# A change to a kernel

A Trainium2 kernel in Tile. Each change is traced through the code before it is run; then its result is given, and at the end why.

## The inputs

The reference program's inputs, by name, type and shape:

~~~text
x: float32 [32, 64, 256]
ctx_2048: float32 [32, 64, 256]
mask_BxS2_bk0: bool [32, 64]
L0_attn_Wq: float32 [256, 256]
L0_attn_bq: float32 [256]
L0_attn_Wk: float32 [256, 64]
L0_attn_bk: float32 [64]
L0_attn_Wv: float32 [256, 64]
L0_attn_bv: float32 [64]
L0_attn_Wo: float32 [256, 256]
L0_attn_bo: float32 [256]
L0_attn_alpha: float32 [16]
L0_xattn_gamma: float32 []
L0_ffn_Wr: float32 [8, 256]
L0_ffn_Wg: float32 [8, 176, 256]
L0_ffn_Wu: float32 [8, 176, 256]
L0_ffn_Wd: float32 [8, 256, 176]
L0_ffn_Wsg: float32 [352, 256]
L0_ffn_Wsu: float32 [352, 256]
L0_ffn_Wsd: float32 [256, 352]
L1_attn_W_in: float32 [1288, 256]
L1_attn_conv_w: float32 [768, 4]
L1_attn_conv_b: float32 [768]
L1_attn_dt_bias: float32 [8]
L1_attn_A_log: float32 [8]
L1_attn_D: float32 [8]
L1_attn_norm_weight: float32 [512]
L1_attn_W_out: float32 [256, 512]
L1_xattn_norm_w: float32 [256]
L1_xattn_wq: float32 [256, 256]
L1_xattn_wk: float32 [256, 256]
L1_xattn_wv: float32 [256, 256]
L1_xattn_wo: float32 [256, 256]
L1_xattn_wg: float32 [256, 256]
L1_ffn_gate_w: float32 [8, 256]
L1_ffn_w1: float32 [704, 256]
L1_ffn_w3: float32 [704, 256]
L1_ffn_w2: float32 [256, 704]
L1_ffn_a1: float32 [8, 16, 256]
L1_ffn_b1: float32 [8, 704, 16]
L1_ffn_a3: float32 [8, 16, 256]
L1_ffn_b3: float32 [8, 704, 16]
L1_ffn_a2: float32 [8, 16, 704]
L1_ffn_b2: float32 [8, 256, 16]
~~~

## The kernel

This version passes the check below. Parts that the changes do not touch are left out, as marked.

~~~python
import math
from contextlib import ExitStack, nullcontext
import numpy as np
import concourse.bass as bass
import concourse.tile as tile
from concourse import mybir
from concourse._compat import with_exitstack
F32 = mybir.dt.float32
F32R = mybir.dt.float32r
U8 = mybir.dt.uint8
I32 = mybir.dt.int32
AF = mybir.ActivationFunctionType
ALU = mybir.AluOpType
AX = mybir.AxisListType
PSUM = bass.MemoryType.PSUM
DRAM = bass.MemoryType.DRAM
MUL, ADD, SUB, MAX, MIN = ALU.mult, ALU.add, ALU.subtract, ALU.max, ALU.min
P = 128
B, S, D = 32, 64, 256
NT = B * S // P
NB = 4
TPB = NT // NB
BT = TPB * P
NEG = -1.0e30
LN_EPS = 1e-5
E0, F0, FS0 = 8, 176, 352
EF = E0 * F0
FT = EF + FS0
NSC = (FS0 + P - 1) // P
NS = (2 * NT * P + E0 * (P - 1)) // P
HF = F0 // 2
F1 = 704
NF1 = (F1 + P - 1) // P
_OFF, C_W = {}, 0
for _n, _w in (
    ("cos", 16), ("sin", 8), ("nsin", 8), ("caus", 64), ("hm", 8), ("gm", 4), ("ones2", 32),
    ("tri", 64), ("after", P), ("id", P), ("lt", 64), ("selA", P), ("selB", P),
    ("mA", 1), ("mB", 1), ("jm", 4), ("two", P), ("ahead", 64), ("selb", P),
):
    _OFF[_n] = (C_W, C_W + _w)
    C_W += _w
def _bc(ap, axis, n):
    ap = ap.unsqueeze(axis)
# ... lines 44 to 76 stand in the diff
R3 = 1, 5, 11, 12, 13, 14, 15
A3P = 2
NR5 = 2
D6 = 2
@with_exitstack
def decoder_kernel(ctx: ExitStack, tc: tile.TileContext, a, out):
    nc = tc.nc
    mm = nc.tensor.matmul
    tt = nc.vector.tensor_tensor
    gtt = nc.gpsimd.tensor_tensor
    const = ctx.enter_context(tc.tile_pool(name="const", bufs=1))
    res = ctx.enter_context(tc.tile_pool(name="res", bufs=1))
    sm = ctx.enter_context(tc.tile_pool(name="sm", bufs=3))
    dram = ctx.enter_context(tc.tile_pool(name="dram", bufs=1, space=DRAM))
    banks = {}
    def use_psum(phase, name, **bufs):
        banks.clear()
        for tag, n in bufs.items():
            banks[tag] = phase.enter_context(
                tc.tile_pool(name=f"{name}{tag}", bufs=n, space=PSUM)
            )
    def ps1(name, tag="s"):
        return banks[tag].tile([P, 512], F32, tag=tag, name=name)
    def ps2(name, tag="d"):
        return banks[tag].tile([P, 2, 512], F32, tag=tag, name=name)
    def split(hi, lo, src, hi_engine=nc.gpsimd, lo_engine=nc.gpsimd):
        if hi_engine is nc.scalar:
            nc.scalar.copy(hi, src)
        else:
            hi_engine.tensor_copy(hi, src)
        lo_engine.tensor_tensor(lo, src, hi, SUB)
    def fetch(parts, src, stage, lo_engine=nc.gpsimd, scale=None):
        shape = list(src.shape)
        s = stage[0:shape[0], 0:int(np.prod(shape[1:]))]
        if len(shape) == 3:
            s = s.rearrange("p (k n) -> p k n", k=shape[1])
        nc.sync.dma_start(out=s, in_=src)
        if scale is not None:
            scale(s)
        split(*parts, s, nc.scalar, lo_engine)
    def mm3(o, terms, start=True, stop=True, again=False):
        n = len(terms)
        for k, ((lh, ll), (rh, rl)) in enumerate(terms):
            for f, (x, y) in enumerate(((ll, rh), (lh, rl), (lh, rh))):
                mm(
# ... lines 122 to 130 left out
    def rsqrt_of(dst, src, eps, scale=1.0):
        nc.scalar.activation(dst, src, AF.Ln, bias=eps, scale=scale)
        nc.scalar.activation(dst, dst, AF.Exp, scale=-0.5)
# ... lines 134 to 136 left out
    K = {n: cst[:, lo:hi] for n, (lo, hi) in _OFF.items()}
    ident, hmask, tri = K["id"], K["hm"], K["tri"]
    def exact(pool, n):
        t = pool.tile([P, P], F32R, name=n + "r")
        nc.scalar.copy(t, K[n])
        return t
    def spread(name, w, pool):
        n = a[w].shape[0]
# ... lines 145 to 154 left out
    xTh = [res.tile([P, 2, BT], F32R, name=f"xTh{i}") for i in range(NB)]
    xTl = [res.tile([P, 2, BT], F32R, name=f"xTl{i}") for i in range(NB)]
    def xT_of(blk, k, s=slice(None)):
        return xTh[blk][:, k, s], xTl[blk][:, k, s]
    def halves(w, *idx):
        return w[0][idx], w[1][idx]
    def ln_stats(t, mv):
        st = sm.tile([P, 6], F32, name="ln_st")
        nc.vector.bn_stats(st, t)
        nc.vector.bn_aggr(mv, st)
    def ln_apply(i, t, mean, rstd):
        nc.vector.tensor_scalar(xt[i], t, mean, rstd, SUB, MUL)
    def transpose_x(i):
        blk, j = divmod(i, TPB)
# ... lines 169 to 176 left out
        tt(xTl[blk][:, :, j * P:(j + 1) * P], v, h, SUB)
    def layernorm(i, t, transposed=True, on_act=False):
        mv = sm.tile([P, 2], F32, name="ln_mv")
        ln_stats(t, mv)
        yield
        rs = sm.tile([P, 1], F32, name="ln_rs")
        rsqrt_of(rs, mv[:, 1:2], eps_ln)
        yield
        if on_act:
            nm = sm.tile([P, 1], F32, name="ln_nm")
# ... lines 187 to 191 left out
        if transposed:
            yield
            yield from transpose_x(i)
    def rsqrt_newton(dst, v, n):
        half = sm.tile([P, n], I32, name="rq_half")
        nc.vector.tensor_scalar(half, v.bitcast(I32), 1, None, ALU.arith_shift_right)
        nc.vector.tensor_scalar(dst.bitcast(I32), half, -1.0, float(0x5F3759DF), MUL, ADD)
        u = sm.tile([P, n], F32, name="rq_u")
        for _ in range(3):
            nc.vector.scalar_tensor_tensor(u, dst, -0.5, dst, MUL, MUL)
            tt(u, u, v, MUL)
            last = nc.vector.scalar_tensor_tensor(dst, u, 1.5, dst, ADD, MUL)
        return last
    def layernorm_block(blk, ts, transposed=True, order=None):
        mv = sm.tile([P, TPB, 2], F32, name="ln_mv4")
        with tc.issue_after(order.pop()) if order else nullcontext():
# ... lines 208 to 210 left out
        rs = sm.tile([P, TPB], F32, name="ln_rs4")
        v = sm.tile([P, TPB], F32, name="ln_v4")
        nc.vector.tensor_scalar(v, mv[:, :, 1], LN_EPS, None, ADD)
        last = rsqrt_newton(rs, v, TPB)
        if order is not None:
            order.append(last.ins)
        for j in range(TPB):
            ln_apply(blk * TPB + j, ts[j], mv[:, j, 0:1], rs[:, j:j + 1])
            yield
            if transposed:
                yield from transpose_x(blk * TPB + j)
    def ranks(pool, scratch, sc, n):
        gt, eq = scratch.rearrange("p (a n e j) -> a p n e j", a=2, e=8, j=8)
        of_j = _bc(sc, 2, 8)
        of_e = _bc(sc, 3, 8)
        tt(gt, of_j, of_e, ALU.is_gt)
        tt(eq, of_j, of_e, ALU.is_equal)
        tt(eq, eq, _bc(K["lt"].rearrange("p (e j) -> p e j", e=8), 1, n), MUL)
        tt(gt, gt, eq, ADD)
        rk = pool.tile([P, n, 8], F32, name="rk")
        nc.vector.tensor_reduce(rk, gt, AX.X, ADD)
        return rk
    def router_logits(pool, stage, blk, wr):
        pl = ps1("pl")
        mm3(pl[0:8, :], [(halves(wr, slice(None), k), xT_of(blk, k)) for k in range(2)])
        lt = stage()[0:8]
        nc.scalar.copy(lt, pl[0:8, :])
        yield
        pt = ps1("plt")
        for j in range(TPB):
            nc.tensor.transpose(pt[:, 8 * j:8 * j + 8], lt[:, j * P:(j + 1) * P], ident[0:8, 0:8])
        lg = pool.tile([P, TPB, 8], F32, name="lg")
        nc.vector.tensor_copy(lg, pt[:, 0:8 * TPB].rearrange("p (j e) -> p j e", e=8))
        yield
        return lg
# ... lines 246 to 257 stand in the diff
        cms.append(pool.tile([P, 2, 4, 4, 32], F32, name=f"cm{n}", bufs=1))
        xss.append(pool.tile([P, 4, D], F32R, name=f"xs{n}", bufs=1))
    def init2(n):
        cp, cm, xs = cps[n], cms[n], xss[n]
        nc.gpsimd.memset(xs[96:128].bitcast(F32), 0.0)
        nc.gpsimd.memset(cm, 0.0)
        for j in range(4):
            c = (24 + j) % 27
            nc.gpsimd.memset(cm[:, :, :, j, c:c + 1], 1.0)
        yield
        for j in range(4):
            nc.gpsimd.memset(cp[0:96, :, j].bitcast(F32), 0.0)
            yield
        for j in range(4):
            nc.vector.tensor_copy(
                cp[96:128, :, j], _bc(_bc(K["jm"][96:128, j:j + 1], 1, 4), 3, D)[:, :, 0]
            )
            yield
    def copy2(n):
        nc.sync.dma_start(out=xss[n][96:128].bitcast(F32), in_=xss[0][96:128].bitcast(F32))
        nc.sync.dma_start(out=cms[n], in_=cms[0])
        nc.sync.dma_start(out=cps[n].bitcast(F32), in_=cps[0].bitcast(F32))
    dcs = [dram.tile([P, 8, 3, D], F32, name=f"dc{n}") for n in range(2)]
    def stack_context(pool, n, dq):
        parts = [pool.tile([P, D], F32R, name=f"c{k}", bufs=1) for k in "hl"]
        fetch(
            parts,
            a["ctx"][n * 1024:(n + 1) * 1024, :]
            .rearrange("(p d) q -> p d q", d=8)[:, dq, :],
            pool.tile([P, D], F32, name="cn", bufs=1),
        )
        for c, v in enumerate((parts[0], parts[0], parts[1])):
            nc.sync.dma_start(out=dcs[n][:, dq, c, :], in_=v.bitcast(F32))
    def rows2(i, pool):
        xh, xl = (pool.tile([P, D], F32R, name="x2" + k, tag="c" + k, bufs=1) for k in "hl")
        split(xh, xl, xt[i], nc.scalar)
        dx = dram.tile([P, 3, D], F32, name=f"dx{i}")
        nc.sync.dma_start(out=dx[:, 0:3:2, :], in_=_bc(xh.bitcast(F32), 1, 2))
        nc.sync.dma_start(out=dx[:, 1, :], in_=xl.bitcast(F32))
        nc.sync.dma_start(
            out=xss[i % NR][0:96].bitcast(F32), in_=dx.rearrange("(a r) c q -> (r c) a q", a=4)
# ... lines 299 to 304 stand in the diff
                out=cp[24 * j:24 * j + 24, :, j].bitcast(F32),
                in_=dcs[n][16 * t:16 * t + 16]
                .rearrange("(a j) d c q -> j (d c) a q", j=4)[j],
            )
        cT = w2p.tile([P, 2, P], F32, name="cT")
        nc.sync.dma_start(
            out=cT,
            in_=a["ctxT"].rearrange("(k p) t -> p k t", p=P)[:, :, i * P:(i + 1) * P],
        )
        for j in range(4):
            nc.gpsimd.tensor_copy(
# ... lines 316 to 326 stand in the diff
            h = w0p.tile([P, 2, n], F32R, name=name + "h")
            lo = w0p.tile([P, 2, n], F32R, name=name + "l")
            for k in range(2):
                fetch((h[:, k], lo[:, k]), src[:, k, :], stage(), lo_engine)
            return h, lo
        def load_xT(blk, at, n, lo_engine):
            f = slice(at, at + n)
            parts = xTh[blk][:, :, f], xTl[blk][:, :, f]
            fetch(
                parts,
                a["xT"].rearrange("(k p) t -> p k t", p=P)[:, :, blk * BT + at:blk * BT + at + n],
                stage(), lo_engine,
# ... lines 339 to 343 left out
        bias = w0p.tile([P, 640], F32R, name="bias")
        nc.gpsimd.memset(bias.bitcast(F32), 0.0)
        for f in (slice(0, 384), slice(384, 640)):
            b0 = stage()[0:1, 0:f.stop - f.start]
            nc.sync.dma_start(out=b0, in_=a["L0_bias"][:, f])
            split(bias[0:1, f], bias[32:33, f], b0, nc.scalar, nc.vector)
        two, idr = exact(w0p, "two"), exact(w0p, "id")
        alpha = spread("alpha", "L0_alpha", w0p)
        load_xT(0, P, P, nc.vector)
        load_x(0)
        caus = w0p.tile([P, 8, S], F32R, name="caus")
        nc.gpsimd.tensor_copy(caus, _bc(K["caus"], 1, 8))
# ... lines 356 to 362 stand in the diff
            nc.gpsimd.memset(t, 0.0)
            vbd.append(t)
        def prepare():
            for i in range(2, TPB):
                load_x(i)
            yield
            for blk in range(1, NB):
                for at in range(0, BT, 2 * P):
                    load_xT(blk, at, 2 * P, nc.vector)
                for i in range(blk * TPB, (blk + 1) * TPB):
# ... lines 373 to 392 stand in the diff
            blk, j = divmod(i, TPB)
            s = slice(j * P, (j + 1) * P)
            pq = ps1("pq")
            mm(pq[:, 0:384], lhsT=two, rhs=bias[:, 0:384], start=True, stop=False)
            mm3(
                pq[:, 0:384], [(xT_of(blk, k, s), halves(wqkv, slice(None), k)) for k in range(2)],
                start=False,
            )
            yield
            vb = [vbd[(2 * i + b) % NV] for b in range(2)]
# ... lines 403 to 412 left out
            rn = sm.tile([P, 20], F32, name="rn")
            nc.vector.tensor_reduce(rn, sq, AX.X, ADD)
            nc.vector.tensor_scalar(rn, rn, 1e-18, None, MAX)
            yield
            nc.scalar.activation(rn, rn, AF.Ln)
            nc.scalar.activation(rn, rn, AF.Exp, scale=0.5)
            yield
            nc.vector.tensor_scalar(rn, rn, 1e-6, None, ADD)
            nc.vector.reciprocal(rn, rn)
            tt(rn[:, 0:16], rn[:, 0:16], alpha, MUL)
            qk = wk.tile([P, 20, 16], F32, name="qk")
            tt(qk, pq[:, 0:320].rearrange("p (h d) -> p h d", d=16), _bc(rn, 2, 16), MUL)
            yield
            ro = wk.tile([P, 20, 16], F32, name="ro")
            tt(ro, qk, _bc(K["cos"], 1, 20), MUL)
            cr = wk.tile([P, 20, 8, 2], F32, name="cr", tag="scr")
            pair = qk.rearrange("p h (d two) -> p h d two", two=2)
            gtt(cr[:, :, :, 0], pair[:, :, :, 1], _bc(K["nsin"], 1, 20), MUL)
            gtt(cr[:, :, :, 1], pair[:, :, :, 0], _bc(K["sin"], 1, 20), MUL)
            yield
            tt(ro, ro, cr.rearrange("p h d two -> p h (d two)"), ADD)
# ... lines 434 to 437 left out
            kv = _bc(ro[:, 16:20, :].rearrange("p g d -> p (g d)"), 1, 2)
# ... lines 439 to 441 left out
            gtt(kx[:, 1], kv, kx[:, 0], SUB)
            gtt(qx[:, :, 1], qv, qx[:, :, 0], SUB)
# ... lines 444 to 465 left out
            gtt(
                kbd.rearrange("p v b g s -> p (v b) g s"),
                _bc(kT.rearrange("p (v s) -> p v s", s=S), 2, 4),
                _bc(_bc(K["gm"], 1, 4), 3, S), MUL,
# ... lines 470 to 472 left out
            for b in range(2):
                psc = ps1("psc")
                mm(psc, lhsT=idr, rhs=caus.rearrange("p h s -> p (h s)"), start=True, stop=False)
                for p in range(2):
                    for v in range(2):
                        mm(
# ... lines 479 to 483 left out
                sc.append(psc.rearrange("p (h s) -> p h s", s=S))
            yield
            pr = wk.tile([P, 2, 8, S], F32, name="pr")
            mx = sm.tile([P, 2, 8], F32, name="mx")
            for b in range(2):
                nc.vector.tensor_reduce(mx[:, b], sc[b], AX.X, MAX)
                tt(pr[:, b], sc[b], _bc(mx[:, b], 2, S), SUB)
            yield
            nc.scalar.activation(pr, pr, AF.Exp)
            yield
            ppt = []
            for b in range(2):
                ppt.append(ps1("ppt"))
# ... lines 497 to 508 left out
            for b in range(2):
                for c in range(4):
                    mm(
# ... lines 512 to 514 left out
            for c in range(4):
                mm(
                    pav[32 * c:32 * c + 32, 256:512],
                    lhsT=K["ones2"], rhs=prT[:, :, c, :], start=True, stop=True,
# ... lines 519 to 522 left out
            nc.scalar.activation(R, R, AF.Exp, scale=-1.0)
# ... lines 524 to 534 left out
            nc.scalar.copy(yh, yf)
            yield
            gtt(yl, yf, yh, SUB)
            yield
            po = ps1("po")
            mm(po[:, 0:D], lhsT=two, rhs=bias[:, 384:640], start=True, stop=False)
            mm3(po[:, 0:D], [
                ((yh[:, n, :], yl[:, n, :]), halves(wo0, slice(None), n)) for n in range(2)
            ], start=False)
            yield
# ... lines 545 to 716 stand in the diff
            for g in range(4):
                for h in range(0, 4, 2):
                    for c in range(2):
                        pS = ps1("pS", "sS")
                        mm(
                            pS, lhsT=xs[0:96, g, c * P:(c + 1) * P],
                            rhs=cp[0:96, g, h:h + 2, :].rearrange("p h q -> p (h q)"),
                            start=True, stop=True,
                        )
                        nc.vector.tensor_reduce(
                            nm[:, c, g, h:h + 2], pS.rearrange("p (h l) -> p h l", h=2),
                            AX.X, MAX, negate=True,
                        )
                    yield
            nmx = wk2.tile([P, 2, 4, 4, 2], F32R, name="nmx")
# ... lines 732 to 738 left out
            ms = wk2.tile([32, D], F32, name="ms", bufs=1)
# ... lines 740 to 744 left out
            for _ in range(G2[1]):
                yield
            pw = ps1("pw", "sW")
            def weigh(es, j):
                for k in range(2):
                    for g in range(4):
                        mm(
# ... lines 752 to 755 left out
            before = None
            for j in range(4):
                es = []
                for g in range(4):
                    pT = ps1("pT", "sT")
                    for k in range(2):
                        mm(
# ... lines 763 to 766 left out
                    e = wk2.tile([P, 2, D], F32, name="e", bufs=NE)
                    nc.scalar.activation(e.rearrange("p k f -> p (k f)"), pT, AF.Exp, scale=isq)
                    es.append(e)
                    if g % 2:
                        yield
                if before is not None:
                    weigh(*before)
                before = (es, j)
            weigh(*before)
            done2.add(i)
            if i + NR < NT:
                ctx2(i + NR)
            ab = wk2.tile([P, 2, D], F32, name="ab")
# ... lines 780 to 782 left out
            for n in range(2):
                mm(pD[:, 0:D], lhsT=K[("selA", "selB")[n]], rhs=ab[:, n], start=n == 0, stop=n == 1)
            rd = wk2.tile([P, D], F32, name="rd", bufs=1)
            nc.scalar.activation(rd, pD[:, 0:D], AF.Ln)
            nc.scalar.activation(rd, rd, AF.Exp, scale=-1.0)
            u = wk2.tile([P, D], F32, name="u2", bufs=1)
            tt(u, pD[:, 0:D], rd, MUL)
            nc.vector.scalar_tensor_tensor(rd, u, 2.0, rd, SUB, MUL)
            o = wk2.tile([P, D], F32, name="o2")
            gtt(o, ab[:, 1], K["mB"].to_broadcast([P, D]), MUL)
            gtt(ab[:, 0], ab[:, 0], K["mA"].to_broadcast([P, D]), MUL)
            gtt(o, o, ab[:, 0], ADD)
            yield
            gtt(o, o, rd, MUL)
            if X2 == 0:
                yield
                nc.vector.scalar_tensor_tensor(xt[i], o, ngamma, xt[i], MUL, ADD)
            else:
                gtt(o, o, ngamma.to_broadcast([P, D]), MUL)
                gtt(xt[i], o, xt[i], ADD)
                yield
            for _ in layernorm(i, xt[i], on_act=X2 == 2):
                yield
# ... lines 806 to 820 stand in the diff
    with ExitStack() as phase:
        w3p = phase.enter_context(tc.tile_pool(name="w3p", bufs=1))
        wk = phase.enter_context(tc.tile_pool(name="p3", bufs=2))
        use_psum(phase, "p3", sA=3, sG=3, s=2)
        gu = [[
            cp.rearrange("p a j q -> p (a j q)")[:, 0:E0 * 2 * F0]
            .rearrange("p (e f) -> p e f", e=E0) for cp in cps[0:2]
        ], both(w3p, "gu1", E0, 2 * F0)]
        wd = [both(w3p, f"wd{c}", E0, D, rows=HF) for c in range(2)]
        def rest3():
            for k in range(2):
                for n, w in enumerate("gu"):
                    src = a[f"L0_{w}"][k * P:(k + 1) * P, 0:EF].rearrange("p (e f) -> p e f", e=E0)
                    for e in (slice(0, 4), slice(4, 8)):
                        fetch(
                            halves(gu[k], slice(None), e, slice(n * F0, (n + 1) * F0)),
                            src[:, e], stage3(),
                        )
                        yield
            src = a["L0_d"][0:EF].rearrange("(e c p) n -> p c e n", c=2, p=HF)
            for c in range(2):
                for e in range(0, E0, 2):
                    e = slice(e, e + 2)
                    fetch(halves(wd[c], slice(None), e), src[:, c, e], stage3(), nc.vector)
                    yield
        begun = set()
        def shared3(blk):
            acc = [ps1("acc3", "sA") for _ in range(2)]
            late = []
            def down(c, m, h):
                for n in range(2):
                    f = slice(n * P, (n + 1) * P)
                    mm3(
                        acc[n], [(halves(w3[c][1], slice(0, m), f), h)],
                        start=c == 0, stop=c == NSC - 1,
                    )
            for c in range(NSC):
                m = size3(c)
                pg = []
                for w in range(2):
                    pg.append(ps1("pg3", "sG"))
                    mm3(pg[w][0:m], [
                        (halves(w3[c][0], slice(None), w, k), xT_of(blk, k)) for k in range(2)
# ... lines 864 to 866 left out
                begun.add(blk)
                sg = wk.tile([P, BT], F32, name="sg")
                nc.scalar.activation(sg[0:m], pg[0][0:m], AF.Silu)
                h = wk.tile([P, BT], F32, name="h")
                tt(h[0:m], pg[1][0:m], sg[0:m], MUL)
                hx = [wk.tile([P, BT], F32R, name=f"h{n}") for n in "hl"]
# ... lines 873 to 876 left out
                late.append((c, m, (hx[0][0:m], hx[1][0:m])))
                if len(late) > 1:
                    down(*late.pop(0))
# ... lines 880 to 882 left out
            dT = [wk.tile([P, BT], F32, name="dT", tag="h") for _ in range(2)]
            for n in range(2):
                nc.scalar.copy(dT[n], acc[n])
            for j in range(TPB):
# ... lines 887 to 892 left out
                tt(t, pt[:, 0:D], t, ADD)
            yield
        words = []
        def slot3(t):
            g = wk.tile([P, D + 1], F32, name="g3", bufs=4)
            nc.gpsimd.indirect_dma_start(
                out=g, out_offset=None, in_=xd,
                in_offset=bass.IndirectOffsetOnAxis(ap=e3["tok"][:, t:t + 1], axis=0),
            )
            if not words:
                words.extend(
                    nc.tensor.value_load(e3["words"][0:1, n:n + 1], min_val=0, max_val=2 ** 24 - 1)
                    for n in range(5)
                )
            e = nc.tensor.compute_val(words[t // 8] // 8 ** (t % 8) % 8)
# ... lines 908 to 912 left out
            xs = [wk.tile([P, 2, P], F32R, name=f"xg{n}") for n in "hl"]
# ... lines 914 to 933 left out
            hs = [wk.tile([HF, 2, P], F32R, name=f"hs{n}") for n in "hl"]
# ... lines 935 to 948 left out
        for _ in rest3():
            pass
        def routing():
            n = 0
            for _ in router3(wk, lambda: wk.tile([P, BT], F32, name="sg"), NB - 1):
# ... lines 954 to 966 left out
        _interleave([slot3(t) for t in range(NS)], W3)
        _interleave([shared3(blk) for blk in range(H3, NB)], 2)
# ... lines 969 to 977 left out
    def load6(c, pool, stage):
# ... lines 979 to 984 left out
        for n in range(2):
            src = a["L1_w13"][n].rearrange("(k p) n -> p k n", p=P)[:, :, f]
            fetch(halves(w13, slice(None), slice(None), n), src, stage(), eng)
            yield
        for n in range(2):
# ... lines 990 to 992 left out
            at = slice(m * n % P, m * n % P + m)
# ... lines 994 to 996 left out
        for w, src in (a2, a["L1_a2"][f, :]), (w2, a["L1_w2"][f, :]):
# ... lines 998 to 1004 left out
    def start6():
        blocks4[-1].close()
        w6e = layer6.enter_context(tc.tile_pool(name="w6e", bufs=1, side="right"))
        def stage():
            return w6e.tile([P, D], F32, name="stg6e")
        wr6, a13 = both(w6e, "wr6", 2, 8), both(w6e, "a13", 2, 2, P)
        sel = w6e.tile([P, 5, P], F32R, name="sel6")
        rT = w6e.tile([P, BT], F32R, name="rT")
        rts = [w6e.tile([P, TPB, 32], F32R, name=f"rt6{n}") for n in range(2)]
        e6.update(wr=wr6, a13=a13, sel=sel, rT=rT, rts=rts)
# ... lines 1015 to 1018 left out
        for n in range(2):
            src = a["L1_a13"][n].rearrange("(k p) n -> p k n", p=P)
# ... lines 1021 to 1029 left out
    def router6(wk, stage, blk):
        lg = yield from router_logits(wk, stage, blk, e6["wr"])
        rt = e6["rts"][blk % 2]
        mx = sm.tile([P, TPB], F32, name="rt_mx")
        nc.vector.tensor_reduce(mx, lg, AX.X, MAX)
        ex = wk.tile([P, TPB, 8], F32, name="rt_ex")
# ... lines 1036 to 1038 left out
        rk = ranks(wk, stage(), lg, TPB)
        yield
        w = wk.tile([P, 2, TPB], F32, name="rt_w")
        for n in range(2):
            oh = rt[:, :, 8 * n:8 * n + 8]
            nc.vector.tensor_scalar(oh, rk, float(n), None, ALU.is_equal)
            g = wk.tile([P, TPB, 8], F32, name="rt_g")
            tt(g, ex, oh, MUL)
            nc.vector.tensor_reduce(w[:, n], g, AX.X, ADD)
        den = wk.tile([P, TPB], F32, name="rt_den")
# ... lines 1049 to 1053 left out
        for _ in range(4):
# ... lines 1055 to 1060 left out
    with ExitStack() as phase:
        w4p = phase.enter_context(tc.tile_pool(name="w4p", bufs=1))
        wk = phase.enter_context(tc.tile_pool(name="p4", bufs=2))
# ... lines 1064 to 1066 left out
            pool = blocks4[n].enter_context(tc.tile_pool(name=f"b4{n}", bufs=1, side="right"))
# ... lines 1068 to 1070 left out
        def load_split4(pool, name, src, k, n, scale=None):
            h = pool.tile([P, k, n], F32R, name=name + "h")
            lo = pool.tile([P, k, n], F32R, name=name + "l")
# ... lines 1074 to 1093 left out
        after, idr = exact(w4p, "after"), exact(w4p, "id")
# ... lines 1095 to 1098 left out
        dax = [w4p.tile([P, NT, 8], F32R, name=f"da{n}") for n in "hl"]
        stage_of, used4, done4 = [0] * NB, set(), set()
        def stage():
            return wk.tile([P, BT], F32, name="scr", bufs=1)
# ... lines 1103 to 1170 left out
        def tile4(i):
# ... lines 1172 to 1174 left out
            ra = [wk.tile([P, 8, S], F32R, name=f"ra{n}", tag="cv", bufs=4) for n in "hl"]
# ... lines 1176 to 1192 left out
            pc = ps1("pc")
            mm(pc, lhsT=idr, rhs=ahead.rearrange("p h l -> p (h l)"), start=True, stop=False)
            for n in range(2):
                mm(
                    pc, lhsT=after, rhs=ra[n].rearrange("p h l -> p (h l)"),
# ... lines 1198 to 1246 left out
            yT = [wk.tile([P, 4, P], F32R, name=f"yT{n}") for n in "hl"]
# ... lines 1248 to 1327 left out
        def tile5(i):
# ... lines 1329 to 1374 left out
            mx = sm.tile([P, 2, 8], F32, name="mx")
# ... lines 1376 to 1420 left out
            yx = [wk.tile([P, 4, P], F32R, name=f"y5{n}", tag=f"yT{n}")[:, 0:2] for n in "hl"]
# ... lines 1422 to 1467 left out
        programs = [tile4(i) for i in range(NT)]
# ... lines 1469 to 1471 left out
        for blk in range(NB):
# ... lines 1473 to 1486 left out
    with ExitStack() as phase:
        w6p = phase.enter_context(tc.tile_pool(name="w6p", bufs=1))
        wk = phase.enter_context(tc.tile_pool(name="p6", bufs=2))
        use_psum(phase, "p6", d=2, sA=2, s=2)
        def stage():
            return wk.tile([P, D], F32, name="stg6")
# ... lines 1493 to 1506 left out
                got[name] = [wk.tile([P, 2, BT], F32R, name=name + n) for n in "hl"]
# ... lines 1508 to 1564 left out
                    x = [wk.tile([P, BT], F32R, name=f"g6{k}{n}") for k in "hl"]
# ... lines 1566 to 1632 left out
            lx = [wk.tile([P, BT], F32R, name=f"g6{k}0") for k in "hl"]
# ... lines 1634 to 1677 left out
        for n, _ in enumerate(prologue6(0, gots[0])):
# ... lines 1679 to 1691 left out
        before = None
        for blk in range(NB):
            main = block6(blk, gots[blk])
            programs = [main]
            if blk == 0:
                programs = [loads, main, *last]
# ... lines 1698 to 1700 left out
def _consts():
    c = np.zeros((P, C_W), np.float32)
    def put(name, v):
        lo, hi = _OFF[name]
# ... lines 1705 to 1734 left out
def _places():
    p = np.arange(P)
    own = [np.tile(p, (P, 1)), p[:, None] < p[None, :], P * np.arange(2 * NT)[None, :] + p[:, None]]
    own.append(np.tile(8 ** np.arange(8), (P, 1)))
# ... lines 1739 to 1799 left out
~~~

## The check

Each version is built for the chip and then run in the instruction-level simulator with its race detector on. The run must end, and the outputs must be finite and agree with the reference within bounds. A version can fail by a data race, a semaphore race, a deadlock, NaN or inf, wrong values, a read of memory that it has not written, or a refusal by the build. The simulator fills memory that was never written with NaN and refuses most reads of bytes that still belong to an earlier tile. Tile gives a tile its slot at its first write; tiles of one tag take their slots in the order in which the code first writes them, while other ready work may be reordered; a deadlock over slots is found when the kernel is built. The race detector takes semaphore waits and drains, with what follows from them, as order. Queue order serves between TensorE's matmuls and transposes, except in the row-tile case below; on another engine it does not order a compute instruction's write after an earlier compute instruction's read, whatever the distance. It also counts as data races, when nothing orders them, two engines on one PSUM bank and 32-partition quadrant, reads included; two matmuls from different row tiles of one tiling mode into one bank and quadrant; and two Pool instructions in which different Q7 cores both read or both write the same 16 partitions, the cores being counted from each operand's start partition. A wait on an engine's compute instruction covers its earlier compute instructions. Most reads of SBUF or PSUM bytes last written under another tensor's name are refused, padding included.

## Change 1, to the kernel above

~~~diff
--- before.py
+++ after.py
@@ -44,33 +44,40 @@
     shape = list(ap.shape)
     shape[axis] = n
     return ap.to_broadcast(shape)
-def _interleave(programs, width, lag=1, aside=()):
-    waiting, running, since, aside = list(programs), [], lag, list(aside)
-    beside = []
-    while waiting or running or aside or beside:
-        if waiting and len(running) < width and (since >= lag or not running):
-            ready, g = waiting[0] if isinstance(waiting[0], tuple) else (None, waiting[0])
-            if ready is None or ready():
-                waiting.pop(0)
-                running.append(g)
-                since = 0
+def _interleave(programs, width, lag=1, aside=(), other=((), 0, 1)):
+    lists = [
+        [list(p), [], w, la, la] for p, w, la in ((programs, width, lag), other)
+    ]
+    aside, beside = list(aside), []
+    while aside or beside or any(x[0] or x[1] for x in lists):
+        for x in lists:
+            waiting, running, w, la, since = x
+            if waiting and len(running) < w and (since >= la or not running):
+                ready, g = waiting[0] if isinstance(waiting[0], tuple) else (None, waiting[0])
+                if ready is None or ready():
+                    waiting.pop(0)
+                    running.append(g)
+                    x[4] = 0
         for x in list(aside):
             if x[0]():
                 aside.remove(x)
                 beside.append(x[1])
-        assert running or beside
-        for some in running, beside:
+        assert beside or any(x[1] for x in lists)
+        for some in [x[1] for x in lists] + [beside]:
             for g in list(some):
                 if next(g, "end") == "end":
                     some.remove(g)
-        since += 1
+        for x in lists:
+            x[4] += 1
 UPTO = 6
-B1, W1, L1 = 2, 6, 2
+B1, W1, L1 = 1, 4, 4
+K1 = 4
+NV = 8
 L4, L5, W5 = 2, 2, 11
 I5 = 9
 A3 = 2
-N2 = 4
-NE = 8
+N2 = 3
+NE = 6
 X2 = 0
 W2, L2, G2 = 5, 8, (4, 4)
 H3, W3, S3 = 2, 7, (1,)
@@ -246,12 +253,12 @@
     def dump():
         for i in range(NT):
             nc.sync.dma_start(out=out[i * P:(i + 1) * P, :], in_=xt[i])
-    N1, NR = 3, N2
+    NR = N2
     under = ctx.enter_context(ExitStack())
     layer0 = ctx.enter_context(ExitStack())
     w1p = under.enter_context(tc.tile_pool(name="w1p", bufs=1))
     w2p = layer0.enter_context(tc.tile_pool(name="w2p", bufs=1))
-    cps, cms, xss = [], [], []
+    cps, cms, xss, placed2 = [], [], [], set()
     def planes(pool):
         n = len(cps)
         cps.append((w1p if n < 2 else pool).tile([P, 4, 4, D], F32R, name=f"cp{n}", bufs=1))
@@ -299,6 +306,7 @@
         )
     def ctx2(i):
         cp, cm = cps[i % NR], cms[i % NR]
+        placed2.add(i)
         n, t = divmod(i, 8)
         for j in range(4):
             nc.sync.dma_start(
@@ -316,11 +324,156 @@
                 cm[:, :, :, j, 8 * j:8 * j + 8],
                 cT.rearrange("p k (a j d) -> p k a j d", a=4, j=4)[:, :, :, j],
             )
+    EARLY3 = 3
+    w3, e3 = {}, {}
+    layer3 = ctx.enter_context(ExitStack())
+    xd = dram.tile([2 * NT * P, D + 1], F32, name="xd")
+    by_choice = xd.rearrange("(n i p) d -> p n i d", n=2, p=P)
+    yd = dram.tile([NS * P, D], F32, name="yd")
+    def size3(c):
+        return min(P, FS0 - c * P)
+    def both(pool, name, *shape, rows=P):
+        return [pool.tile([rows, *shape], F32R, name=name + n) for n in "hl"]
+    def load3(c, pool, stage):
+        m = size3(c)
+        f = slice(EF + c * P, EF + c * P + m)
+        gu, wd = both(pool, f"gu{c}", 2, 2, m), both(pool, f"wd{c}", D)
+        w3[c] = gu, wd
+        for n, w in enumerate(("L0_g", "L0_u")):
+            src = a[w].rearrange("(k p) n -> p k n", p=P)[:, :, f]
+            fetch(halves(gu, slice(None), n), src, stage(), nc.vector)
+            yield
+        fetch(halves(wd, slice(0, m)), a["L0_d"][f, :], stage())
+        yield
+    def start3():
+        w3e = layer3.enter_context(tc.tile_pool(name="w3e", bufs=1, side="right"))
+        e3["pool"] = w3e
+        wr = both(w3e, "wr3", 2, 8)
+        oh = w3e.tile([P, 2, NT, 8], F32, name="oh3")
+        wt = w3e.tile([P, 2, NT], F32, name="wt3")
+        sel = w3e.tile([P, NT + 1, 8], F32R, name="sel3")
+        e3.update(wr=wr, oh=oh, wt=wt, sel=sel)
+        nc.gpsimd.memset(sel[:, NT].bitcast(F32), 0.0)
+        places = w3e.tile([P, 2 * P + 2 * NT + 8], F32, name="places")
+        nc.sync.dma_start(out=places, in_=a["places"])
+        for n, lo, hi in (
+            ("iota", 0, P), ("before", P, 2 * P), ("tid", 2 * P, 2 * P + 2 * NT),
+            ("octal", 2 * P + 2 * NT, 2 * P + 2 * NT + 8),
+        ):
+            K[n] = places[:, lo:hi]
+        fetch(wr, a["L0_r"].rearrange("(k p) n -> p k n", p=P), scratch3())
+        yield
+        for c in range(EARLY3):
+            yield from load3(c, w3e, scratch3)
+    def scratch3():
+        return stage3()[:, 0:BT]
+    def stage3():
+        return e3["pool"].tile([P, 4 * F0], F32, name="stg3", bufs=2)
+    def router3(wk, scratch, blk):
+        lg = yield from router_logits(wk, scratch, blk, e3["wr"])
+        mx = wk.tile([P, TPB], F32, name="rt_mx")
+        nc.vector.tensor_reduce(mx, lg, AX.X, MAX)
+        ex = wk.tile([P, TPB, 8], F32, name="rt_ex")
+        tt(ex, lg, _bc(mx, 2, 8), SUB)
+        yield
+        nc.scalar.activation(ex, ex, AF.Exp)
+        yield
+        den = wk.tile([P, TPB], F32, name="rt_den")
+        nc.vector.tensor_reduce(den, ex, AX.X, ADD)
+        nc.vector.reciprocal(den, den)
+        tt(ex, ex, _bc(den, 2, 8), MUL)
+        rk = ranks(wk, scratch(), ex, TPB)
+        i = slice(blk * TPB, (blk + 1) * TPB)
+        nc.vector.tensor_scalar(e3["sel"][:, i], rk, 1.5, None, ALU.is_lt)
+        for n in range(2):
+            oh = e3["oh"][:, n, i]
+            nc.vector.tensor_scalar(oh, rk, float(n), None, ALU.is_equal)
+            g = wk.tile([P, TPB, 8], F32, name="rt_g")
+            tt(g, ex, oh, MUL)
+            nc.vector.tensor_reduce(e3["wt"][:, n, i], g, AX.X, ADD)
+            nc.sync.dma_start(out=by_choice[:, n, i, D], in_=e3["wt"][:, n, i])
+        yield
+    def route3(pool, wk):
+        before = exact(pool, "before")
+        ones = pool.tile([P, P], F32R, name="ones3")
+        nc.gpsimd.memset(ones.bitcast(F32), 1.0)
+        oh, sel = e3["oh"], e3["sel"]
+        pc = ps1("pc3", "sA")[:, 0:(NT + 1) * 8]
+        mm(pc, lhsT=before, rhs=sel.rearrange("p i e -> p (i e)"), start=True, stop=False)
+        for i in range(NT):
+            mm(
+                pc[:, (i + 1) * 8:].rearrange("p (i e) -> p i e", e=8), lhsT=ones,
+                rhs=_bc(sel[:, i], 1, NT - i), start=False, stop=i == NT - 1,
+            )
+        yield
+        n8 = wk.tile([P, 8], I32, name="n8")
+        nc.vector.tensor_scalar(n8, pc[:, NT * 8:], float(P - 1), None, ADD)
+        nc.vector.tensor_scalar(n8, n8, 7, None, ALU.arith_shift_right)
+        nf = wk.tile([P, 8], F32, name="nf")
+        nc.vector.tensor_copy(nf, n8)
+        m8 = wk.tile([P, 8, 8], F32, name="m8", bufs=1)
+        tt(m8, K["lt"].rearrange("p (e j) -> p e j", e=8), _bc(nf, 1, 8), MUL)
+        off = wk.tile([P, 8], F32, name="off")
+        nc.vector.tensor_reduce(off, m8, AX.X, ADD)
+        at = wk.tile([P, NT, 8], F32, name="at")
+        nc.vector.scalar_tensor_tensor(
+            at, _bc(off, 1, NT), float(P), pc[:, 0:NT * 8].rearrange("p (i e) -> p i e", e=8),
+            MUL, ADD,
+        )
+        tmp = wk.tile([P, 2, NT, 8], F32, name="tmp3", bufs=1)
+        tt(tmp, oh, _bc(at, 1, 2), MUL)
+        at2 = wk.tile([P, 2 * NT], F32, name="at2")
+        nc.vector.tensor_reduce(at2.rearrange("p (n i) -> p n i", n=2), tmp, AX.X, ADD)
+        ati = sm.tile([P, 2 * NT], I32, name="ati", bufs=1)
+        nc.vector.tensor_copy(ati, at2)
+        part = []
+        for n, (op, c) in enumerate(((ALU.arith_shift_right, 7), (ALU.bitwise_and, P - 1))):
+            v = wk.tile([P, 2 * NT], I32, name=f"pi{n}")
+            nc.vector.tensor_scalar(v, ati, c, None, op)
+            part.append(wk.tile([P, 2 * NT], F32, name=f"pf{n}"))
+            nc.vector.tensor_copy(part[n], v)
+        slot, row = part
+        yield
+        pi = ps1("pi3", "sA")[:, 0:40]
+        for n in range(0, 2 * NT, 2):
+            if n % 6 == 0:
+                m = min(6, 2 * NT - n)
+                ta = wk.tile([P, D + 1], F32R, name="ta3", tag="g3", bufs=4)
+                ta = ta[:, 0:40 * m].rearrange("p (m t) -> p m t", t=40)
+                tt(ta, _bc(K["iota"][:, 0:40], 1, m), _bc(slot[:, n:n + m], 2, 40), ALU.is_equal)
+                tt(ta, ta, _bc(K["tid"][:, n:n + m], 2, 40), MUL)
+            ra = wk.tile([P, 2, P], F32R, name="ra3", tag="xg" + "hl"[n // 2 % 2])
+            for m in range(2):
+                (nc.gpsimd if n % 8 == A3P else nc.vector).tensor_scalar(
+                    ra[:, m], K["iota"], row[:, n + m:n + m + 1], None, ALU.is_equal
+                )
+                mm(pi, lhsT=ra[:, m], rhs=ta[:, (n + m) % 6], start=n + m == 0, stop=n + m == 2 * NT - 1)
+            if n % 8 == 6:
+                yield
+        tok = pool.tile([P, 40], I32, name="tok3")
+        nc.vector.tensor_copy(tok, pi)
+        tt(off, off, nf, ADD)
+        le = wk.tile([P, 40, 8], F32, name="le", bufs=1)
+        tt(le, _bc(off, 1, 40), _bc(K["iota"][:, 0:40], 2, 8), ALU.is_le)
+        ex = wk.tile([P, 40], F32, name="ex3")
+        nc.vector.tensor_reduce(ex, le, AX.X, ADD)
+        ev = ex.rearrange("p (w j) -> p w j", j=8)
+        nc.vector.tensor_scalar(ex, ex, float(E0 - 1), None, MIN)
+        tt(ev, ev, _bc(K["octal"], 1, 5), MUL)
+        wf = wk.tile([P, 5], F32, name="wf3")
+        nc.vector.tensor_reduce(wf, ev, AX.X, ADD)
+        words = pool.tile([P, 5], I32, name="words")
+        nc.vector.tensor_copy(words, wf)
+        e3.update(at=ati, tok=tok, words=words)
+        yield
     with ExitStack() as phase:
-        w0p = phase.enter_context(tc.tile_pool(name="w0p", bufs=1))
-        use_psum(phase, "p1", s=3)
-        wk = phase.enter_context(tc.tile_pool(name="p1", bufs=B1))
-        st = phase.enter_context(tc.tile_pool(name="st1", bufs=2))
+        use_psum(phase, "p2", sT=2, sS=2, sW=1, s=3)
+        wk2 = phase.enter_context(tc.tile_pool(name="p2", bufs=2))
+        phase1 = phase.enter_context(ExitStack())
+        done1, begun2 = set(), set()
+        w0p = phase1.enter_context(tc.tile_pool(name="w0p", bufs=1))
+        wk = phase1.enter_context(tc.tile_pool(name="p1", bufs=B1))
+        st = phase1.enter_context(tc.tile_pool(name="st1", bufs=2))
         def stage():
             return st.tile([P, 512], F32, name="stg")
         def load_split(name, src, n, lo_engine):
@@ -356,7 +509,6 @@
         load_xT(0, 2 * P, 2 * P, nc.vector)
         load_x(1)
         wo0 = load_split("wo0", a["L0_o"].rearrange("k p n -> p k n"), 256, nc.gpsimd)
-        NV = 16
         vbd = []
         for n in range(NV):
             t = w0p.tile([P, 2, 32], F32, name=f"vbd{n}")
@@ -373,20 +525,20 @@
                     load_x(i)
                 for _ in range(4):
                     yield
-            for _ in range(N1):
+            for _ in range(NR):
                 planes(w2p)
             for _ in init2(0):
                 yield
                 yield
-            for n in range(1, N1):
+            for n in range(1, NR):
                 copy2(n)
                 yield
                 yield
             for dq in range(8):
-                stack_context(st, 0, dq)
-                yield
-                yield
-            for i in range(N1):
+                stack_context(wk2, 0, dq)
+                yield
+                yield
+            for i in range(NR):
                 ctx2(i)
                 yield
         def tile1(i):
@@ -545,172 +697,20 @@
             t = wk.tile([P, D], F32, name="t")
             tt(t, po[:, 0:D], xt[i], ADD)
             yield from layernorm(i, t, transposed=False)
-            if i < N1:
-                rows2(i, st)
-        _interleave([tile1(0), prepare()] + [tile1(i) for i in range(1, NT)], W1 + 1, L1)
-    if UPTO == 1:
-        return dump()
-    EARLY3 = 3
-    w3, e3 = {}, {}
-    layer3 = ctx.enter_context(ExitStack())
-    xd = dram.tile([2 * NT * P, D + 1], F32, name="xd")
-    by_choice = xd.rearrange("(n i p) d -> p n i d", n=2, p=P)
-    yd = dram.tile([NS * P, D], F32, name="yd")
-    def size3(c):
-        return min(P, FS0 - c * P)
-    def both(pool, name, *shape, rows=P):
-        return [pool.tile([rows, *shape], F32R, name=name + n) for n in "hl"]
-    def load3(c, pool, stage):
-        m = size3(c)
-        f = slice(EF + c * P, EF + c * P + m)
-        gu, wd = both(pool, f"gu{c}", 2, 2, m), both(pool, f"wd{c}", D)
-        w3[c] = gu, wd
-        for n, w in enumerate(("L0_g", "L0_u")):
-            src = a[w].rearrange("(k p) n -> p k n", p=P)[:, :, f]
-            fetch(halves(gu, slice(None), n), src, stage(), nc.vector)
-            yield
-        fetch(halves(wd, slice(0, m)), a["L0_d"][f, :], stage())
-        yield
-    def start3():
-        w3e = layer3.enter_context(tc.tile_pool(name="w3e", bufs=1, side="right"))
-        e3["pool"] = w3e
-        wr = both(w3e, "wr3", 2, 8)
-        oh = w3e.tile([P, 2, NT, 8], F32, name="oh3")
-        wt = w3e.tile([P, 2, NT], F32, name="wt3")
-        sel = w3e.tile([P, NT + 1, 8], F32R, name="sel3")
-        e3.update(wr=wr, oh=oh, wt=wt, sel=sel)
-        nc.gpsimd.memset(sel[:, NT].bitcast(F32), 0.0)
-        places = w3e.tile([P, 2 * P + 2 * NT + 8], F32, name="places")
-        nc.sync.dma_start(out=places, in_=a["places"])
-        for n, lo, hi in (
-            ("iota", 0, P), ("before", P, 2 * P), ("tid", 2 * P, 2 * P + 2 * NT),
-            ("octal", 2 * P + 2 * NT, 2 * P + 2 * NT + 8),
-        ):
-            K[n] = places[:, lo:hi]
-        fetch(wr, a["L0_r"].rearrange("(k p) n -> p k n", p=P), scratch3())
-        yield
-        for c in range(EARLY3):
-            yield from load3(c, w3e, scratch3)
-    def scratch3():
-        return stage3()[:, 0:BT]
-    def stage3():
-        return e3["pool"].tile([P, 4 * F0], F32, name="stg3", bufs=2)
-    def router3(wk, scratch, blk):
-        lg = yield from router_logits(wk, scratch, blk, e3["wr"])
-        mx = wk.tile([P, TPB], F32, name="rt_mx")
-        nc.vector.tensor_reduce(mx, lg, AX.X, MAX)
-        ex = wk.tile([P, TPB, 8], F32, name="rt_ex")
-        tt(ex, lg, _bc(mx, 2, 8), SUB)
-        yield
-        nc.scalar.activation(ex, ex, AF.Exp)
-        yield
-        den = wk.tile([P, TPB], F32, name="rt_den")
-        nc.vector.tensor_reduce(den, ex, AX.X, ADD)
-        nc.vector.reciprocal(den, den)
-        tt(ex, ex, _bc(den, 2, 8), MUL)
-        rk = ranks(wk, scratch(), ex, TPB)
-        i = slice(blk * TPB, (blk + 1) * TPB)
-        nc.vector.tensor_scalar(e3["sel"][:, i], rk, 1.5, None, ALU.is_lt)
-        for n in range(2):
-            oh = e3["oh"][:, n, i]
-            nc.vector.tensor_scalar(oh, rk, float(n), None, ALU.is_equal)
-            g = wk.tile([P, TPB, 8], F32, name="rt_g")
-            tt(g, ex, oh, MUL)
-            nc.vector.tensor_reduce(e3["wt"][:, n, i], g, AX.X, ADD)
-            nc.sync.dma_start(out=by_choice[:, n, i, D], in_=e3["wt"][:, n, i])
-        yield
-    def route3(pool, wk):
-        before = exact(pool, "before")
-        ones = pool.tile([P, P], F32R, name="ones3")
-        nc.gpsimd.memset(ones.bitcast(F32), 1.0)
-        oh, sel = e3["oh"], e3["sel"]
-        pc = ps1("pc3", "sA")[:, 0:(NT + 1) * 8]
-        mm(pc, lhsT=before, rhs=sel.rearrange("p i e -> p (i e)"), start=True, stop=False)
-        for i in range(NT):
-            mm(
-                pc[:, (i + 1) * 8:].rearrange("p (i e) -> p i e", e=8), lhsT=ones,
-                rhs=_bc(sel[:, i], 1, NT - i), start=False, stop=i == NT - 1,
-            )
-        yield
-        n8 = wk.tile([P, 8], I32, name="n8")
-        nc.vector.tensor_scalar(n8, pc[:, NT * 8:], float(P - 1), None, ADD)
-        nc.vector.tensor_scalar(n8, n8, 7, None, ALU.arith_shift_right)
-        nf = wk.tile([P, 8], F32, name="nf")
-        nc.vector.tensor_copy(nf, n8)
-        m8 = wk.tile([P, 8, 8], F32, name="m8", bufs=1)
-        tt(m8, K["lt"].rearrange("p (e j) -> p e j", e=8), _bc(nf, 1, 8), MUL)
-        off = wk.tile([P, 8], F32, name="off")
-        nc.vector.tensor_reduce(off, m8, AX.X, ADD)
-        at = wk.tile([P, NT, 8], F32, name="at")
-        nc.vector.scalar_tensor_tensor(
-            at, _bc(off, 1, NT), float(P), pc[:, 0:NT * 8].rearrange("p (i e) -> p i e", e=8),
-            MUL, ADD,
-        )
-        tmp = wk.tile([P, 2, NT, 8], F32, name="tmp3", bufs=1)
-        tt(tmp, oh, _bc(at, 1, 2), MUL)
-        at2 = wk.tile([P, 2 * NT], F32, name="at2")
-        nc.vector.tensor_reduce(at2.rearrange("p (n i) -> p n i", n=2), tmp, AX.X, ADD)
-        ati = sm.tile([P, 2 * NT], I32, name="ati", bufs=1)
-        nc.vector.tensor_copy(ati, at2)
-        part = []
-        for n, (op, c) in enumerate(((ALU.arith_shift_right, 7), (ALU.bitwise_and, P - 1))):
-            v = wk.tile([P, 2 * NT], I32, name=f"pi{n}")
-            nc.vector.tensor_scalar(v, ati, c, None, op)
-            part.append(wk.tile([P, 2 * NT], F32, name=f"pf{n}"))
-            nc.vector.tensor_copy(part[n], v)
-        slot, row = part
-        yield
-        pi = ps1("pi3", "sA")[:, 0:40]
-        for n in range(0, 2 * NT, 2):
-            if n % 6 == 0:
-                m = min(6, 2 * NT - n)
-                ta = wk.tile([P, D + 1], F32R, name="ta3", tag="g3", bufs=4)
-                ta = ta[:, 0:40 * m].rearrange("p (m t) -> p m t", t=40)
-                tt(ta, _bc(K["iota"][:, 0:40], 1, m), _bc(slot[:, n:n + m], 2, 40), ALU.is_equal)
-                tt(ta, ta, _bc(K["tid"][:, n:n + m], 2, 40), MUL)
-            ra = wk.tile([P, 2, P], F32R, name="ra3", tag="xg" + "hl"[n // 2 % 2])
-            for m in range(2):
-                (nc.gpsimd if n % 8 == A3P else nc.vector).tensor_scalar(
-                    ra[:, m], K["iota"], row[:, n + m:n + m + 1], None, ALU.is_equal
-                )
-                mm(pi, lhsT=ra[:, m], rhs=ta[:, (n + m) % 6], start=n + m == 0, stop=n + m == 2 * NT - 1)
-            if n % 8 == 6:
-                yield
-        tok = pool.tile([P, 40], I32, name="tok3")
-        nc.vector.tensor_copy(tok, pi)
-        tt(off, off, nf, ADD)
-        le = wk.tile([P, 40, 8], F32, name="le", bufs=1)
-        tt(le, _bc(off, 1, 40), _bc(K["iota"][:, 0:40], 2, 8), ALU.is_le)
-        ex = wk.tile([P, 40], F32, name="ex3")
-        nc.vector.tensor_reduce(ex, le, AX.X, ADD)
-        ev = ex.rearrange("p (w j) -> p w j", j=8)
-        nc.vector.tensor_scalar(ex, ex, float(E0 - 1), None, MIN)
-        tt(ev, ev, _bc(K["octal"], 1, 5), MUL)
-        wf = wk.tile([P, 5], F32, name="wf3")
-        nc.vector.tensor_reduce(wf, ev, AX.X, ADD)
-        words = pool.tile([P, 5], I32, name="words")
-        nc.vector.tensor_copy(words, wf)
-        e3.update(at=ati, tok=tok, words=words)
-        yield
-    with ExitStack() as phase:
-        use_psum(phase, "p2", sT=2, sS=3, sW=1, s=2)
-        wk2 = phase.enter_context(tc.tile_pool(name="p2", bufs=2))
+            done1.add(i)
+        def close1():
+            phase1.close()
+            yield
         isq = 1.0 / math.sqrt(8.0)
         done2, ln2 = set(), set()
-        def more2():
-            for i in range(N1, NR):
-                planes(wk2)
-                yield from init2(i)
-                ctx2(i)
-                yield
         def tile2(i):
             assert i < NR or i - NR in done2
             cp, cm, xs = cps[i % NR], cms[i % NR], xss[i % NR]
-            if i >= N1:
-                rows2(i, wk2)
+            rows2(i, wk2)
             if i < 4:
                 for dq in (2 * i, 2 * i + 1):
                     stack_context(wk2, 1, dq)
+            begun2.add(i)
             for _ in range(G2[0]):
                 yield
             nm = wk2.tile([P, 2, 4, 4], F32, name="nm")
@@ -806,15 +806,23 @@
             for n in range(2):
                 nc.sync.dma_start(out=by_choice[:, n, i, 0:D], in_=xt[i])
             ln2.add(i)
-        _interleave([tile2(i) for i in range(NT)], W2, L2, [
-            (lambda: True, more2()),
-            (lambda: len(ln2) >= A3, start3())
-        ] + [
-            (
-                lambda n=(blk + 1) * TPB: ln2 >= set(range(n)),
-                router3(wk2, scratch3, blk),
-            ) for blk in range(NB - 1)
-        ])
+        def ready1(i):
+            return lambda: i < K1 or i - K1 in begun2
+        def ready2(i):
+            return lambda: i in done1 and i in placed2
+        _interleave(
+            [tile1(0), prepare()] + [(ready1(i), tile1(i)) for i in range(1, NT)], W1 + 1, L1,
+            [(lambda: len(done1) == NT, close1())]
+            + [(lambda: len(done1) == NT and len(ln2) >= A3, start3())]
+            + [
+                (
+                    lambda n=(blk + 1) * TPB: "wr" in e3 and ln2 >= set(range(n)),
+                    router3(wk2, scratch3, blk),
+                ) for blk in range(NB - 1)
+            ], ([(ready2(i), tile2(i)) for i in range(NT)], W2, L2),
+        )
+    if UPTO == 1:
+        return dump()
     if UPTO <= 2:
         return dump()
     layer0.close()
~~~

### Trace

1. The diff, hunk by hunk, in its order.
 - `_interleave`: keeps two program lists, each `[waiting, running, width, lag, since]`, plus `aside`/`beside`.
 - Constants: B1 2→1, W1 6→4, L1 2→4, K1=4 new, NV 16→8, N2 4→3, NE 8→6.
 - N1 goes and NR = 3. `placed2` is new, and `ctx2` adds to it.
 - `EARLY3` through `route3` move up as text.
 - PSUM pools become `sT=2, sS=2, sW=1, s=3`, opened around both phases. `wk2` opens first, then `phase1` with w0p, wk, st.
 - `prepare` builds NR planes and uses `wk2` in `stack_context`.
 - `tile1` ends with `done1.add(i)` instead of `rows2`. `close1` is new and `more2` is gone.
 - `tile2` always calls `rows2(i, wk2)`, then `begun2.add(i)`.
 - One `_interleave` call runs both lists, gated by `ready1` and `ready2`.

2. Scheduler, first trips. Each `since` starts at its lag, so tile1(0) starts in round 0. `x[4] = 0` and then the closing `+= 1` mean that the next start comes 4 rounds later: prepare in round 4, tile1(1) in 8, tile1(2) in 12, tile1(3) in 16. Width 5 admits all of these. The name `x` is reused by the aside loop, but each loop rebinds it. List 1 stays empty-handed until `ready2(0)`.

3. Can `assert beside or any(...)` fire? tile1(4) needs 0 in `begun2`; tile2(0) needs 0 in `done1` and `placed2`. prepare is in list 0 and reaches `ctx2(0)` without a gate. Middle trip: if tile2(i-1) was the last begun, tile1 is admitted up to i+3, so done1(i) can be reached. placed2(i) comes from tile2(i-3), after `done2.add`. If nothing runs in list 1, tile2(i) is ready and `not running` admits it. Last trip: tile1(15) needs begun2(11), and tile2(15) needs placed2(15), set by tile2(12). The assertion holds throughout.

4. Does tile1 read inputs before they are loaded in program order? prepare's first step loads x for tiles 2 and 3 in round 4, and tile1(2) starts in round 12. Blocks 1 to 3 are loaded before the planes, and tile1(4) cannot start before tile2(0) begins, so after that whole part of prepare. Each tile2 `layernorm` overwrites only its own 128 xT columns, after `i in done1`.

5. vbd is persistent, so a reuse that is too early gives wrong values, not a wait. `vb = [vbd[(2 * i + b) % NV] ...]` with NV=8 gives tile 0 slots 0,1, tile 3 slots 6,7, and tile 4 slots 0,1 again. Is tile 0 finished in code before tile 4 writes? tile1(i+4) needs `i in begun2`, tile2(i) needs `i in done1`, and `done1.add(i)` is tile1's last statement. K1=4 is exactly NV/2, so the reuse is covered.

6. Planes. `cps[i % NR]` with NR=3: tile 3 reuses plane 0. `ctx2(3)` is called in tile2(0) after the last `weigh`, and `rows2(3)` comes only with 3 in `placed2`. The memsets or copies of rows 96:128 of xs come in `init2`/`copy2` before any `rows2`; rows2 used to run at the end of tile1, and it has moved. `copy2(n)` reads cps[0] before `ctx2(0)`. Every plane is therefore written before it is read.

7. dcs. prepare fills dcs[0] for dq 0..7 before `ctx2(0)`. dcs[1] is filled in tile2(0) to tile2(3). Its first reader is `ctx2(8)`, called at the end of tile2(5), which starts later than tile2(3). All eight dq slices are written by then.

8. NE=6 is the sharpest count. Per j four `e` tiles are made, and `weigh(*before)` follows the next four, so eight are named before the first release. Is that a cycle? e1..e4 come from j=0 and e5,e6 take the last slots. The Exp into e7 waits for e1, which `weigh(j0)` frees. On TensorE the pT matmuls for e7 and e8 stand before that weigh. sT=2: pT7 takes the slot freed by the Exp of e5, and pT8 the slot freed by e6. Both matmuls run without e7, `weigh(j0)` runs, e1..e4 are freed, and e7 proceeds. Middle: e7..e10 take those four slots; e11 waits for `weigh(j1)`, while pT11 and pT12 again occupy the two banks. Last: e15 waits for `weigh(j2)`, with the same shape. Six is the minimum and it suffices for one tile.

9. Do two tile2 programs overlap in this stretch? The stretch takes eight yields (two per j). The start distance is at least L2=8, so tile B's first pT falls in the round where tile A resumes with `weigh(j2)` and `weigh(j3)`, and A stands first in `running`. No foreign e or pT stands inside A's stretch. `sW=1`: B's pw is first written four rounds later, after A's `ab` evacuation in code.

10. PSUM total: 2+2+1+3 = 8 banks. sS falls from 3 to 2: each pS is consumed by its own `tensor_reduce` before the next needs more. "s" has three slots and is shared by tile1, `pm`, pD, `pt_x` and the router. Psc takes two slots and needs `pr`.

11. B1=1: does `pr` of tile B wait for a ppt of tile A that stands behind psc B? Psc is at step p, the subtraction at p+1, Exp at p+2, ppt at p+3. Tile1 starts are at least 4 rounds apart, so A's ppt are named before B's psc. The earlier lag of 2 would have put psc in between. Likewise pq needs `qk` four steps later; the previous tile is then four steps ahead and its `cr`/`ro` writes are named. `t` lives about two yields. The lines for the transposes and prT are left out, so their part of this argument stays open.

12. `sm` tags ln_mv and ln_rs (3 slots) now serve both lists. In both, rs follows mv by one yield and list order is fixed, so the order of first writes is the same in both rings. The holder of an mv needs only its own, earlier rs. No cycle appears.

13. Pools. `phase1` is entered last in `phase`, so `close1` frees w0p, wk and st from the top of the stack. `len(done1) == NT` means that no tile1 instruction follows, and prepare's use of `st` is long past. tile2 uses wk2. start3 shares that condition and stands after close1 in `beside`. The routers wait for `"wr" in e3`, set in start3's first step together with the fetch of wr.

14. Space. Known large items: xT 32 KiB, planes 48 KiB, cm and xs 24 KiB, e 12 KiB, xt 16 KiB. The wk tiles are largely left out, so no total can be formed. Halved wk and NV, a smaller NE and one plane fewer offset the joint life of the two phases.

15. Two matmuls from different row tiles in one bank: tile1 and tile2 never share a live PSUM tile, and the addressing inside each is unchanged. No new operand puts GpSimd on PSUM, which the Trainium skill's PSUM page forbids.

16. Weighing. No printed line yields a fault. The riskiest new access is the reuse of vbd after four tiles, closed by `i - K1 in begun2` with `i in done1`; next is e with six slots, closed by sT=2 and L2=8. Residual risk is SBUF space and a slot cycle in unseen tile1 lines with B1=1. The expectation is that the version passes.

Verdict before the run: it passes the check (chance of passing: 73 in 100).

### Result

The version passed the check.

## Why change 1 passed

A near version produced NaN or inf:

~~~text
NonfiniteError: dc0_106 has 6144 nan elements, 25%
~~~

From that version to this one:

~~~diff
--- before.py
+++ after.py
@@ -259,5 +259,5 @@
     w1p = under.enter_context(tc.tile_pool(name="w1p", bufs=1))
     w2p = layer0.enter_context(tc.tile_pool(name="w2p", bufs=1))
-    cps, cms, xss = [], [], []
+    cps, cms, xss, placed2 = [], [], [], set()
     def planes(pool):
         n = len(cps)
@@ -307,4 +307,5 @@
     def ctx2(i):
         cp, cm = cps[i % NR], cms[i % NR]
+        placed2.add(i)
         n, t = divmod(i, 8)
         for j in range(4):
@@ -809,5 +810,5 @@
             return lambda: i < K1 or i - K1 in begun2
         def ready2(i):
-            return lambda: i in done1 and (i < NR or i - NR in done2)
+            return lambda: i in done1 and i in placed2
         _interleave(
             [tile1(0), prepare()] + [(ready1(i), tile1(i)) for i in range(1, NT)], W1 + 1, L1,
~~~

The joined schedule is most fragile at the start of `tile2(0)`. `prepare` runs beside `tile1` and still has to fill `dcs[0]` and the planes.

In the near version `ready2(0)` needed only `0 in done1`, since `i < NR` was true. So `tile2(0)` could start in the middle of `prepare`. After its last `weigh` it calls `ctx2(i + NR)`, which is `ctx2(3)`, and that reads `dcs[0]`.

The message fits such a read. One `j` of `ctx2` reads 4 rows x 8 dq x 3 x 256 = 24576 elements. The reported 6144 are 25% of that, or two of eight `dq` slices. Likely six had been written by `stack_context(wk2, 0, dq)`; the message names `dc0`, not the call or the slices.

Tile can order a read only after writes already issued. A write traced later cannot supply it, and the simulator fills unwritten memory with NaN. That rule comes from the check's text.

Now `placed2.add(i)` stands in `ctx2` and `ready2` asks `i in placed2`. `ctx2(0)` follows all eight `dq` steps in `prepare`, so no `tile2`, and no `ctx2` called from one, comes before `dcs[0]` is full. For `i >= NR`, `ctx2(i)` comes after `done2.add(i - NR)`, so the old condition is still covered.

On a chip. No chip run of this version is shown, and a pass in the simulator leaves that open.

The trace in hindsight. The forecast was right. Steps 3, 6 and 7 decided it: `tile2(0)` needs 0 in `placed2`, and `dcs[0]` is filled "before `ctx2(0)`". Step 7 did not say that `ctx2(3)` depends on the same gate, and step 16 named vbd as the riskiest access, while the near run failed on `dc0`.

Step 8's "Six is the minimum" is unproven: its argument keeps code order on TensorE, while other ready work may be reordered; NE=5 was not run. That six suffice is settled by the pass.

Steps 11 and 14 rested partly on left-out lines. The pass settles both doubts for this build: B1=1 with L1=4 makes no slot cycle, and the joint pools fit.

To carry over. When two phases are merged into one interleaved schedule, check that the start condition of each later-phase program includes every producer still running beside it, here `prepare`, and not only the previous stage of the same tile.
